# A change to a kernel

A Trainium2 kernel in raw Bass. Each change is traced through the code before it is run; then its result is given, and at the end why.

## The inputs

From the reference program:

~~~python
kernel_name = 'mk_conv_attn_hybrid_d2_conv_nchw128_r2_8d187c'
~~~

The reference program's inputs, by name, type and shape:

~~~text
x: float32 [4, 64, 32, 32]
L0_conv_gamma: float32 [64]
L0_conv_beta: float32 [64]
L0_conv_W_in: float32 [256, 64]
L0_conv_conv_w: float32 [128, 1, 4]
L0_conv_conv_b: float32 [128]
L0_conv_W_x: float32 [36, 128]
L0_conv_W_dt: float32 [128, 4]
L0_conv_b_dt: float32 [128]
L0_conv_A_log: float32 [128, 16]
L0_conv_D_skip: float32 [128]
L0_conv_W_out: float32 [64, 128]
L0_conv_W_p: float32 [64, 64]
L0_conv_b_p: float32 [64]
L0_conv_s1: float32 [1]
L0_conv_s2: float32 [1]
L1_attn_Wq: float32 [64, 64]
L1_attn_Wk: float32 [64, 64]
L1_attn_Wv: float32 [64, 64]
L1_ffn_ffn_w1: float32 [33, 19, 64, 256]
L1_ffn_ffn_b1: float32 [33, 19, 256]
L1_ffn_ffn_w2: float32 [33, 19, 256, 64]
L1_ffn_ffn_b2: float32 [33, 19, 64]
L1_ffn_wq: float32 [33, 19, 64, 64]
L1_ffn_wk: float32 [33, 19, 64, 64]
L1_ffn_wv: float32 [33, 19, 64, 64]
L1_ffn_wo: float32 [33, 19, 64, 64]
L1_ffn_attn_mask: bool [33, 19]
L1_ffn_ffn_mask: bool [33, 19]
~~~

## The kernel

This version passes the check below. Parts that the changes do not touch are left out, as marked.

~~~python
import concourse.bass as bass
from concourse import mybir
from contextlib import ExitStack
FP32 = mybir.dt.float32
BF16 = mybir.dt.bfloat16
I32 = mybir.dt.int32
U32 = mybir.dt.uint32
U8 = mybir.dt.uint8
ALU = mybir.AluOpType
ACT = mybir.ActivationFunctionType
AX = mybir.AxisListType
B, C, L = 4, 64, 1024
DI, NS, DR = 128, 16, 4
NSEQ = 2 * B
NSTEP, NOPS, HID = 33, 19, 256
XW = L + 4
HALF = 512
T2C = 2 * L
VW = 66
EPS = 1e-5
SCALE = float(C) ** -0.5
IDN, PAIR, CEN, MEAN, CAUS, SELV, IOTA = 0, 128, 256, 384, 512, 640, 672
CONSTW = IOTA + 72
MASKW = -(-NSTEP * NOPS // 4)
def atleast(eng, sem, value):
    if not isinstance(value, int) or value > 0:
        eng.wait_ge(sem, value)
def settle(eng, sem, value, passed):
    eng.wait_ge(sem, value)
    eng.sem_inc(passed, 1)
def build_prepare(nc, w, inp):
    ctx = ExitStack()
    with ctx:
        def sb(name, shape, dt=FP32):
            return ctx.enter_context(nc.sbuf_tensor(name, shape, dt))
        def sem(name):
            return ctx.enter_context(nc.semaphore(name))
# ... lines 38 to 41 left out
        NCA, NCB, NG, NBC, NDT, NO, NP, NQ, NK, NV, NX = range(11)
# ... lines 43 to 54 left out
        pw = [ctx.enter_context(nc.psum_tensor(f"pw{i}", [128, HALF], FP32)) for i in range(2)]
        pg = pw[0]
        pd = [ctx.enter_context(nc.psum_tensor(f"pd_{i}", [128, L], FP32)) for i in range(2)]
        pv = ctx.enter_context(nc.psum_tensor("pv", [128, L], FP32))
# ... lines 59 to 73 left out
        def _(sp):
            xd = inp["x"].rearrange("b c h w -> c b (h w)")
            sp.dma_start(xx[0:C, :].rearrange("c (b t) -> c b t", b=B), xd).then_inc(x_in, 16)
            xg = inp["x"].rearrange("b (g j) h w -> j g b (h w)", j=8)
            for j in range(8):
                sp.dma_start(xx[C + 8 * j:C + 8 * j + 8, :].rearrange("g (b t) -> g b t", b=B),
                             xg[j, :, :, :]).then_inc(x_in, 16)
            sp.dma_start(win[:, :, :], inp["W_in"].rearrange("(j d) c -> d j c", j=2)).then_inc(w_in, 16)
            sp.dma_start(conv_w[:, :], inp["conv_w"].rearrange("d a k -> d (a k)")).then_inc(w_in, 16)
            for half in range(2):
                sp.dma_start(w["gam"][C * half:C * half + C, :], inp["gamma"].rearrange("(c a) -> c a", a=1)).then_inc(w_in, 16)
                sp.dma_start(w["bet"][C * half:C * half + C, :], inp["beta"].rearrange("(c a) -> c a", a=1)).then_inc(w_in, 16)
            for r in range(2):
                sp.dma_start(w["xst"][C * r:C * r + C, :].rearrange("c (p t) -> c p t", p=2),
                             inp["x"].rearrange("(p r) c h w -> r c p (h w)", r=2)[r, :, :, :]).then_inc(xst_in, 16)
            sp.wait_ge(xst_in, 32)
        @block.gpsimd
        def _(pool):
            nc.gpsimd.memset(nat[:, :, :], 0.0).then_inc(zeroed, 1)
            nc.gpsimd.memset(w["eps"][:, :], EPS).then_inc(zeroed, 1)
            nc.gpsimd.memset(w["xs"][:, :], 0.0).then_inc(zeroed, 1)
            pool.wait_ge(zeroed, 1)
            for i, name in ((0, "s1"), (1, "s2")):
                pool.dma_start(w["scol"][:, i:i + 1], inp[name].rearrange("(a c) -> a c", a=1).broadcast_to((128, 1))).then_inc(pool_w_in, 16)
            pool.dma_start(mask_words[:, 0, :], inp["attn_mask"].rearrange("(a w) -> a w", a=1)).then_inc(pool_w_in, 16)
            pool.dma_start(mask_words[:, 1, :], inp["ffn_mask"].rearrange("(a w) -> a w", a=1)).then_inc(pool_w_in, 16)
            for r in range(2):
                s = slice(C * r, C * r + C)
                for slot, name in ((NP, "W_p"), (NQ, "Wq"), (NK, "Wk"), (NV, "Wv")):
                    pool.dma_start(nat[s, slot, s], inp[name]).then_inc(pool_w_in, 16)
                pool.dma_start(w["bp"][s, :], inp["b_p"].rearrange("(c a) -> c a", a=1)).then_inc(pool_w_in, 16)
            n = NSTEP * NOPS
            nc.gpsimd.memset(w["code"][:, n:], 1000.0).then_inc(code_chain, 1)
            pool.wait_ge(cst_in, 16)
            pool.wait_ge(pool_w_in, 16 * 14)
            nc.gpsimd.tensor_copy(flags[:, :, :], mask_bytes[:, :, 0:NSTEP * NOPS]).then_inc(code_chain, 1)
            pool.wait_ge(code_chain, 2)
            nc.gpsimd.tensor_scalar(flags[:, 1, :], flags[:, 1, :], 2.0, None, ALU.mult).then_inc(code_chain, 1)
            pool.wait_ge(code_chain, 3)
            nc.gpsimd.tensor_tensor(flags[:, 0, :], flags[:, 0, :], flags[:, 1, :], ALU.add).then_inc(code_chain, 1)
            pool.wait_ge(code_chain, 4)
            nc.gpsimd.tensor_scalar(flags[:, 1, :], flags[:, 0, :], 0.0, 1000.0, ALU.is_equal, ALU.mult).then_inc(code_chain, 1)
            pool.wait_ge(code_chain, 5)
            nc.gpsimd.tensor_tensor(flags[:, 0, :], flags[:, 0, :], flags[:, 1, :], ALU.add).then_inc(code_chain, 1)
            pool.wait_ge(code_chain, 6)
            nc.gpsimd.tensor_tensor(w["code"][:, 0:n].rearrange("a (b o) -> a b o", o=NOPS),
                                    flags[:, 0, :].rearrange("a (b o) -> a b o", o=NOPS),
                                    cst[0:1, IOTA:IOTA + NSTEP].unsqueeze(2).broadcast_to((1, NSTEP, NOPS)), ALU.add).then_inc(code_chain, 1)
        @block.scalar
        def _(act):
            act.dma_start(cst[:, :], inp["consts"]).then_inc(cst_in, 16)
            act.wait_ge(zeroed, 1)
            for j, row in ((0, 0), (2, 64), (3, 96), (1, 32)):
                act.dma_start(nat[row:row + 32, NBC, :], inp["W_x"][DR:DR + 32, :]).then_inc(act_w_in, 16)
            act.dma_start(nat[0:DR, NX, :], inp["W_x"][0:DR, :]).then_inc(act_w_in, 16)
            act.dma_start(nat[:, NDT, 0:DR], inp["W_dt"]).then_inc(act_w_in, 16)
            act.dma_start(nat[0:C, NO, :], inp["W_out"]).then_inc(act_w_in, 16)
            act.dma_start(a_log[:, :], inp["A_log"]).then_inc(act_w_in, 16)
            act.dma_start(w["cb"][:, :], inp["conv_b"].rearrange("(d a) -> d a", a=1)).then_inc(act_w_in, 16)
            act.dma_start(w["bdt"][:, :], inp["b_dt"].rearrange("(d a) -> d a", a=1)).then_inc(act_w_in, 16)
            act.dma_start(w["dsk"][:, :], inp["D_skip"].rearrange("(d a) -> d a", a=1)).then_inc(act_w_in, 16)
            act.wait_ge(gn_chain, 4)
            act.wait_ge(zeroed, 2)
            nc.scalar.activation(gdev[:, :], gdev[:, :], ACT.Ln, bias=w["eps"][:, :]).then_inc(gsd_done, 1)
            act.wait_ge(gsd_done, 1)
            nc.scalar.activation(grs[:, :], gdev[:, :], ACT.Exp, scale=-0.5).then_inc(grs_done, 1)
            def square(b):
                act.wait_ge(dev_done, b + 1)
                atleast(act, var_done, b - 1)
                nc.scalar.activation(sq[b % 2][:, :], pd[b % 2][:, :], ACT.Square).then_inc(sq_done, 1)
            def log(b):
                act.wait_ge(var_done, b + 1)
                nc.scalar.activation(sd[b][:, :], pv[:, :], ACT.Ln, bias=w["eps"][:, :]).then_inc(sd_done, 1)
            square(0)
            for b in range(B):
                if b + 1 < B:
                    square(b + 1)
                log(b)
            act.wait_ge(act_w_in, 16 * 11)
            nc.scalar.activation(a_log[:, :], a_log[:, :], ACT.Exp).then_inc(a_exp, 1)
            act.wait_ge(sd_done, B)
            nc.scalar.activation(sd[0][:, :], sd[0][:, :], ACT.Exp, scale=-0.5).then_inc(rs_done, 1)
            act.wait_ge(w_in, 16 * 6)
            act.wait_ge(zeroed, 3)
            for b in range(B):
                if b + 1 < B:
                    nc.scalar.activation(sd[b + 1][:, :], sd[b + 1][:, :], ACT.Exp, scale=-0.5).then_inc(rs_done, 1)
                act.wait_ge(zt_done, b + 1)
                plain, shuffled = b * XW, (B + b) * XW
                nc.scalar.activation(w["xs"][C:128, plain + 4:plain + 4 + L], zt[b][0:C, :], ACT.Identity,
                                     bias=w["bet"][0:C, :], scale=w["gam"][0:C, :])
                nc.scalar.activation(w["xs"][0:C, shuffled + 3:shuffled + 3 + L], zt[b][C:128, :], ACT.Identity,
                                     bias=w["bet"][C:128, :], scale=w["gam"][C:128, :]).then_inc(act_x, 1)
# ... lines 167 to 189 left out
            def group_normed(b):
                atleast(dve, dev_done, b - 1)
                nc.vector.tensor_scalar(z0[b % 2][:, :], xx[:, b * L:(b + 1) * L], gstat[:, 0, b:b + 1], grs[:, b:b + 1],
                                        ALU.subtract, ALU.mult).then_inc(z0_done, 1)
            def keep(b):
                dve.wait_ge(sq_done, b + 1)
                nc.vector.tensor_copy(zt[b][:, :], pd[b % 2][:, :]).then_inc(dev_out, 1)
# ... lines 197 to 200 left out
                if b + 2 < B:
                    group_normed(b + 2)
            dve.wait_ge(w_in, 16 * 6)
            dve.wait_ge(zeroed, 1)
            for slot, lo, hi in ((NCA, 3, 2), (NCB, 1, 0)):
                for part, tap in ((0, lo), (1, hi)):
                    nc.vector.tensor_scalar(nat[:, slot, C * part:C * part + C], win[:, 0, :],
                                            conv_w[:, tap:tap + 1], None, ALU.mult).then_inc(scaled, 1)
            nc.vector.tensor_copy(nat[:, NG, 0:C], win[:, 1, :]).then_inc(scaled, 1)
            def turned_out(n):
                slot, to, by = turns[n]
                dve.wait_ge(turned, n + 1)
                nc.vector.tensor_scalar(to[:, :], pw[n % 2][:, 0:128], by, None, ALU.mult).then_inc(weight_out, 1)
            dve.wait_ge(zeroed, 3)
            for b in range(B):
                turned_out(2 * b)
                turned_out(2 * b + 1)
                if turns[2 * b][1] is wpT:
                    dve.wait_ge(weight_out, 2 * b + 1)
                    nc.vector.tensor_scalar(wpg[:, :], wpT[:, :], w["gam"][:, :], None, ALU.mult).then_inc(wpg_done, 1)
                dve.wait_ge(rs_done, b + 1)
                dve.wait_ge(dev_out, b + 1)
                nc.vector.tensor_tensor(zt[b][:, :], zt[b][:, :], sd[b][:, :], ALU.mult).then_inc(zt_done, 1)
                dve.wait_ge(zt_done, b + 1)
                plain, shuffled = b * XW, (B + b) * XW
                nc.vector.tensor_scalar(w["xs"][0:C, plain + 3:plain + 3 + L], zt[b][0:C, :], w["gam"][0:C, :],
                                        w["bet"][0:C, :], ALU.mult, ALU.add).then_inc(dve_x, 1)
                nc.vector.tensor_scalar(w["xs"][C:128, shuffled + 4:shuffled + 4 + L], zt[b][C:128, :], w["gam"][C:128, :],
                                        w["bet"][C:128, :], ALU.mult, ALU.add).then_inc(dve_x, 1)
            turned_out(8)
            turned_out(9)
            dve.wait_ge(turned, len(turns) + 1)
            nc.vector.tensor_scalar(w["wdt"][:, :], pw[0][:, 0:128], 0.5, None, ALU.mult).then_inc(weight_out, 1)
            dve.wait_ge(wp_centred, 1)
            nc.vector.tensor_copy(w["wp"][:, :], pd[0][:, 0:128])
            nc.vector.tensor_tensor(w["bp"][:, :], w["bp"][:, :], pd[0][:, 128:129], ALU.add)
            dve.wait_ge(a_exp, 1)
            nc.vector.tensor_scalar(w["aneg"][:, :], a_log[:, :], -1.0, None, ALU.mult)
            nc.vector.tensor_scalar(w["hcb"][:, :], w["cb"][:, :], 0.5, None, ALU.mult)
        @block.tensor
        def _(pe):
            pe.wait_ge(cst_in, 16)
            pe.wait_ge(aggr_done, B)
            nc.tensor.matmul(pg[:, 0:2 * B], cst[:, PAIR:PAIR + 128], mv[:, :, :].rearrange("p b s -> p (b s)"),
                             start=True, stop=True).then_inc(pair_done, 1)
            def deviations(b):
                pe.wait_ge(z0_done, b + 1)
                atleast(pe, dev_out, b - 1)
                atleast(pe, sq_done, b - 1)
                for h in range(2):
                    last = nc.tensor.matmul(pd[b % 2][:, h * HALF:(h + 1) * HALF], cst[:, CEN:CEN + 128],
                                            z0[b % 2][:, h * HALF:(h + 1) * HALF], start=True, stop=True)
                last.then_inc(dev_done, 1)
            def variances(b):
                pe.wait_ge(sq_done, b + 1)
                atleast(pe, sd_done, b)
                for h in range(2):
                    last = nc.tensor.matmul(pv[:, h * HALF:(h + 1) * HALF], cst[:, MEAN:MEAN + 128],
                                            sq[b % 2][:, h * HALF:(h + 1) * HALF], start=True, stop=True)
                last.then_inc(var_done, 1)
            deviations(0)
            for b in range(B):
                if b + 1 < B:
                    deviations(b + 1)
                variances(b)
            pe.wait_ge(scaled, 5)
            pe.wait_ge(act_w_in, 16 * 11)
            pe.wait_ge(pool_w_in, 16 * 14)
            for n, (slot, _, _) in enumerate(turns):
                atleast(pe, weight_out, n - 1)
                nc.tensor.transpose(pw[n % 2][:, 0:128], nat[:, slot, :], cst[:, IDN:IDN + 128]).then_inc(turned, 1)
            pe.wait_ge(wpg_done, 1)
            nc.tensor.matmul(pd[0][:, 0:128], cst[:, CEN:CEN + 128], wpg[:, :], start=True, stop=True)
            nc.tensor.matmul(pd[0][:, 128:129], wpT[:, :], w["bet"][:, :], start=True, stop=True).then_inc(wp_centred, 1)
            pe.wait_ge(weight_out, len(turns))
            nc.tensor.matmul(pw[0][:, 0:128], nat[:, NX, :], wdtT[:, :], start=True, stop=True).then_inc(turned, 1)
def build_scan(nc, w, inp):
    ctx = ExitStack()
    with ctx:
        def sb(name, shape, dt=FP32):
            return ctx.enter_context(nc.sbuf_tensor(name, shape, dt))
        def ps(name, shape):
            return ctx.enter_context(nc.psum_tensor(name, shape, FP32))
        def sem(name):
            return ctx.enter_context(nc.semaphore(name))
        u2 = [sb(f"u2_{i}", [DI, L]) for i in range(2)]
        gate = [sb(f"gate_{i}", [DI, L]) for i in range(2)]
        dt = [sb(f"dt_{i}", [DI, L]) for i in range(2)]
        dtu = [sb(f"dtu_{i}", [DI, L]) for i in range(2)]
        bc3 = [sb(f"bc3_{i}", [128, L], BF16) for i in range(2)]
        yg = [sb(f"yg_{i}", [DI, L]) for i in range(2)]
        da = [sb(f"da_{i}", [DI, L]) for i in range(2)]
        cc = [sb(f"cc_{i}", [DI, L]) for i in range(2)]
        hh = [sb(f"hh_{i}", [DI, L]) for i in range(2)]
        hc = [sb(f"hc_{i}", [DI, L]) for i in range(2)]
        th, xb = sb("th", [DI, L]), sb("xb", [DI, L])
        th2, xb2 = sb("th2", [DI, L]), sb("xb2", [DI, L])
        ex, one = sb("ex", [DI, L]), sb("one", [DI, L])
        ln, rl = sb("ln", [DI, L]), sb("rl", [DI, L])
        rest, yt = sb("rest", [128, L]), sb("yt", [DI, L])
        pb = [ps(f"pb_{i}", [DI, L]) for i in range(2)]
        pc = ps("pc", [DI, HALF])
        px = ps("px", [128, HALF])
        py = ps("py", [DI, L])
        b_full, c_full, c_out = sem("b_full"), sem("c_full"), sem("c_out")
        dbu_done, da_done, scan_done = sem("dbu_done"), sem("da_done"), sem("scan_done")
        hc_done, hc_used, y_free, yg_done = sem("hc_done"), sem("hc_used"), sem("y_free"), sem("yg_done")
        px_full, px_free = sem("px_full"), sem("px_free")
        u_done, g_done, e_done, one_done, lost_done, part_done, l_done, dt_done, dtu_done = (
            sem("u_done"), sem("g_done"), sem("e_done"), sem("one_done"), sem("lost_done"), sem("part_done"),
            sem("l_done"), sem("dt_done"), sem("dtu_done"))
        bc1_done, bc_chain = sem("bc1_done"), sem("bc_chain")
        xm_done, stacked = sem("xm_done"), sem("stacked")
        res_scaled, res_added, ysum_done, act_passed = sem("res_scaled"), sem("res_added"), sem("ysum_done"), sem("act_passed")
        res2 = sb("res2", [128, HALF])
        BC_OPS = 3
        PIECES = 8
        ident, xs = w["cst"][:, IDN:IDN + 128], w["xs"]
        def half(h):
            return slice(h * HALF, (h + 1) * HALF)
        def use(q, piece, out_before):
            return PIECES * q + piece + 2 * out_before
        def kinds(q):
            return (0, 2, 3, 1) if isinstance(q, int) and q == 0 else (0, 1, 2, 3)
        def place(q, kind, h):
            return 2 * kinds(q).index(kind) + h
        def bank(q, piece):
            return pc if isinstance(q, int) and q == 0 and piece % 2 else px
        block = ctx.enter_context(nc.Block())
        pool_passed = sem("pool_passed")
        def pe_piece(pe, q, b, s, out_before, piece):
            kind, h, par = kinds(q)[piece // 2], piece % 2, s
            k = use(q, piece, out_before)
            early = isinstance(q, int) and q == 0
            px = bank(q, piece)
            atleast(pe, px_free, k - 1 if early and kinds(q)[(piece - 1) // 2] != 3 else k)
            at = (s * B + b) * XW + h * HALF
            if kind == 0:
                nc.tensor.matmul(px[:, :], w["wca"][:, :], xs[:, bass.ds(at + 3, HALF)], start=True, stop=False)
                last = nc.tensor.matmul(px[:, :], w["wcb"][:, :], xs[:, bass.ds(at + 1, HALF)], start=False, stop=True)
            elif kind == 1:
                last = nc.tensor.matmul(px[:, :], w["wg"][:, :], xs[:, bass.ds(at + 3, HALF)], start=True, stop=True)
            else:
                pe.wait_ge(u_done, 2 * q + h + 1)
                last = nc.tensor.matmul(px[:, :], (w["wdt"] if kind == 2 else w["wbc"])[:, :], u2[par][:, half(h)],
                                        start=True, stop=True)
            last.then_inc(px_full, 1)
        def pe_b(pe, u, n, par, q):
            if n == 0:
                pe.wait_ge(bc_chain, BC_OPS * (q + 1))
            atleast(pe, scan_done, u - 1)
            for h in range(2):
                last = nc.tensor.matmul(pb[n % 2][:, half(h)], w["sel"][:, n, :], bc3[par][:, half(h)], start=True, stop=True)
            last.then_inc(b_full, 1)
        def pe_c(pe, u, n, par, h):
            atleast(pe, c_out, 2 * u + h)
            if isinstance(u, int) and u == 0 and h == 0:
                pe.wait_ge(px_free, PIECES)
            nc.tensor.matmul(pc[:, :], w["sel"][:, NS + n, :], bc3[par][:, half(h)], start=True, stop=True).then_inc(c_full, 1)
        def pe_sum(pe, u, n, q, h):
            if h == 0:
                pe.wait_ge(hc_done, u + 1)
            if n == 0:
                atleast(pe, y_free, 2 * q - 1 + h)
            nc.tensor.matmul(py[:, half(h)], ident, hc[n % 2][:, half(h)], start=(n == 0), stop=(n == NS - 1)).then_inc(hc_used, 1)
        def pe_out(pe, b, h, k):
            atleast(pe, px_free, k)
            pe.wait_ge(ysum_done, b + 1)
            pe.wait_ge(res_added, 2 * b + 2)
            nc.tensor.matmul(px[:, :], w["wo"][:, :], yg[0][:, half(h)], start=True, stop=False)
            nc.tensor.matmul(px[:, :], ident, w["xm"][:, bass.ds(b * L + h * HALF, HALF)], start=False, stop=True).then_inc(px_full, 1)
        def pe_last_out(pe, b, k):
            pe.wait_ge(px_free, k)
            pe.wait_ge(c_out, 2 * NS * NSEQ)
            pe.wait_ge(res_added, 2 * b + 2)
            pe.wait_ge(yg_done, 2 * b + 1)
            for h, bank in ((0, px), (1, pc)):
                nc.tensor.matmul(bank[:, :], ident, w["xm"][:, b * L + h * HALF:b * L + (h + 1) * HALF], start=True, stop=False)
                nc.tensor.matmul(bank[:, :], w["wo"][:, :], yg[0][:, half(h)], start=False, stop=False)
            for h, bank in ((0, px), (1, pc)):
                pe.wait_ge(yg_done, 2 * b + 2 + h)
                nc.tensor.matmul(bank[:, :], w["wo"][:, :], yg[1][:, half(h)], start=False, stop=True).then_inc(px_full, 1)
        def pe_units(pe, b, s, first=False, nxt=None, out=None):
            q, par = 2 * b + s, s
            for n in range(NS):
                u = NS * q + n
                m = (n - 2) % NS
                late = not (first and n < 2)
                pe_c(pe, u, n, par, 0)
                if late:
                    pe_sum(pe, u - 2, m, q if n >= 2 else q - 1, 0)
                if n < NS - 1:
                    pe_b(pe, u + 1, n + 1, par, q)
                elif nxt:
                    pe_b(pe, u + 1, 0, nxt[1], q + 1)
                pe_c(pe, u, n, par, 1)
                if late:
                    pe_sum(pe, u - 2, m, q if n >= 2 else q - 1, 1)
                if nxt and 1 <= n <= PIECES:
                    pe_piece(pe, 2 * nxt[0] + nxt[1], *nxt, n - 1)
                if out and n in (9, 10):
                    pe_out(pe, out[0], n - 9, out[1] + n - 9)
        @block.tensor
        def _(pe):
            for piece in range(PIECES):
                pe_piece(pe, 0, 0, 0, 0, piece)
            pe_b(pe, 0, 0, 0, 0)
            pe_units(pe, 0, 0, first=True, nxt=(0, 1, 0))
            with pe.Fori(0, B - 1) as b:
                pe_units(pe, b, 1, nxt=(b + 1, 0, b))
                pe_units(pe, b + 1, 0, nxt=(b + 1, 1, b), out=(b, use(2 * b + 4, 0, b)))
            b = B - 1
            pe_units(pe, b, 1)
            u = NS * NSEQ
            for back in (2, 1):
                for h in range(2):
                    pe_sum(pe, u - back, NS - back, NSEQ - 1, h)
            pe_last_out(pe, b, use(NSEQ, 0, b))
        def act_piece(act, q, par, out_before, piece):
            kind, h = kinds(q)[piece // 2], piece % 2
            px = bank(q, piece)
            k = use(q, piece, out_before)
            act.wait_ge(px_full, k + 1)
            if kind == 0:
                atleast(act, u_done, 2 * q + h - 1)
                nc.scalar.activation(th[:, half(h)], px[:, :], ACT.Tanh, bias=w["hcb"][:, :], scale=0.5)
                nc.scalar.activation(xb[:, half(h)], px[:, :], ACT.Identity, bias=w["cb"][:, :]).then_inc(px_free, 1)
            elif kind == 1:
                atleast(act, g_done, 2 * q + h - 1)
                nc.scalar.activation(th2[:, half(h)], px[:, :], ACT.Tanh, scale=0.5)
                nc.scalar.activation(xb2[:, half(h)], px[:, :], ACT.Identity).then_inc(px_free, 1)
            elif kind == 2:
                atleast(act, dt_done, q)
                nc.scalar.activation(ex[:, half(h)], px[:, :], ACT.Abs, bias=w["bdt"][:, :])
                nc.scalar.activation(rl[:, half(h)], px[:, :], ACT.Relu, bias=w["bdt"][:, :]).then_inc(px_free, 1)
            else:
                nc.scalar.activation(bc3[par][:, half(h)], px[:, :], ACT.Copy).then_inc(bc1_done, 1)
        def act_one(act, q, out_before, h):
            act.wait_ge(px_free, use(q, place(q, 2, h), out_before) + 1)
            nc.scalar.activation(ex[:, half(h)], ex[:, half(h)], ACT.Exp, scale=-1.0).then_inc(e_done, 1)
            act.wait_ge(e_done, 2 * q + h + 1)
            nc.scalar.activation(one[:, half(h)], ex[:, half(h)], ACT.Identity, bias=1.0).then_inc(one_done, 1)
        def act_ln(act, q):
            act.wait_ge(one_done, 2 * q + 2)
            nc.scalar.activation(ln[:, :], one[:, :], ACT.Ln).then_inc(l_done, 1)
        def act_exp(act, u, n, par, q):
            if n == 0:
                act.wait_ge(dt_done, q + 1)
            atleast(act, scan_done, u - 1)
            nc.scalar.activation(da[n % 2][:, :], dt[par][:, :], ACT.Exp, scale=w["aneg"][:, n:n + 1]).then_inc(da_done, 1)
        def act_c(act, u, n, h):
            act.wait_ge(c_full, 2 * u + h + 1)
            if h == 0:
                atleast(act, hc_done, u - 1)
            nc.scalar.activation(cc[n % 2][:, half(h)], pc[:, :], ACT.Copy).then_inc(c_out, 1)
        def act_out(act, b, h, k, bank=px):
            if isinstance(k, int):
                act.wait_ge(px_full, k + 1)
            else:
                settle(act, px_full, k + 1, act_passed)
            nc.scalar.activation(w["xm"][0:C, bass.ds(b * L + h * HALF, HALF)], bank[0:C, :], ACT.Copy).then_inc(px_free, 1)
        def act_residual(act, b, h):
            if h:
                settle(act, res_added, 2 * b + h, act_passed)
            for i, to in ((0, w["xm"][:, bass.ds(b * L + h * HALF, HALF)]), (1, res2[:, :])):
                last = nc.scalar.activation(to, xs[:, bass.ds((i * B + b) * XW + 3 + h * HALF, HALF)], ACT.Copy,
                                            scale=w["scol"][:, i:i + 1])
            last.then_inc(res_scaled, 1)
        def act_units(act, b, s, nxt=None, out=None):
            q, par = 2 * b + s, s
            for n in range(NS):
                u = NS * q + n
                act_c(act, u, n, 0)
                if nxt and 2 <= n <= PIECES + 1:
                    act_piece(act, 2 * nxt[0] + nxt[1], nxt[1], nxt[2], n - 2)
                if out and n in (10, 11):
                    act_out(act, out[0], n - 10, out[1] + n - 10)
                if s == 1 and n in (12, 14):
                    act_residual(act, b, (n - 12) // 2)
                act_c(act, u, n, 1)
                if n < NS - 1:
                    act_exp(act, u + 1, n + 1, par, q)
                elif nxt:
                    act_exp(act, u + 1, 0, nxt[1], q + 1)
                if nxt and n in (6, 7):
                    act_one(act, 2 * nxt[0] + nxt[1], nxt[2], n - 6)
                if nxt and n == 10:
                    act_ln(act, 2 * nxt[0] + nxt[1])
        @block.scalar
        def _(act):
            for piece in range(PIECES):
                if piece == 6:
                    act_ln(act, 0)
                act_piece(act, 0, 0, 0, piece)
                if piece in (2, 3):
                    act_one(act, 0, 0, piece - 2)
            act_exp(act, 0, 0, 0, 0)
            act_units(act, 0, 0, nxt=(0, 1, 0))
            with act.Fori(0, B - 1) as b:
                act_units(act, b, 1, nxt=(b + 1, 0, b))
                act_units(act, b + 1, 0, nxt=(b + 1, 1, b), out=(b, use(2 * b + 4, 0, b)))
            b = B - 1
            act_units(act, b, 1)
            for h in range(2):
                act_out(act, b, h, use(NSEQ, 0, b) + h, (px, pc)[h])
            act.drain().then_inc(xm_done, 1)
        def dve_piece(dve, q, par, out_before, piece):
            kind, h = kinds(q)[piece // 2], piece % 2
            px = bank(q, piece)
            k = use(q, piece, out_before)
            if kind == 0:
                dve.wait_ge(px_free, k + 1)
                atleast(dve, yg_done, q - 1)
                nc.vector.scalar_tensor_tensor(u2[par][:, half(h)], th[:, half(h)], 1.0, xb[:, half(h)],
                                               ALU.add, ALU.mult).then_inc(u_done, 1)
            elif kind == 1:
                dve.wait_ge(px_free, k + 1)
                atleast(dve, yg_done, q - 1)
                nc.vector.scalar_tensor_tensor(gate[par][:, half(h)], th2[:, half(h)], 1.0, xb2[:, half(h)],
                                               ALU.add, ALU.mult).then_inc(g_done, 1)
            elif kind == 3:
                dve.wait_ge(bc1_done, 2 * q + h + 1)
                if h == 0:
                    atleast(dve, bc_chain, BC_OPS * q)
                nc.vector.tensor_tensor(rest[64:128, half(h)], px[64:128, :], bc3[par][64:128, half(h)],
                                        ALU.subtract).then_inc(px_free, 1)
        def dve_lost(dve, q):
            dve.wait_ge(one_done, 2 * q + 2)
            nc.vector.scalar_tensor_tensor(ex[:, :], one[:, :], 1.0, ex[:, :], ALU.subtract, ALU.subtract).then_inc(lost_done, 1)
        def dve_parts(dve, q, par, out_before):
            dve.wait_ge(px_free, use(q, place(q, 3, 1), out_before) + 1)
            base = BC_OPS * q
            nc.vector.tensor_copy(bc3[par][64:128, :], rest[64:128, :]).then_inc(bc_chain, 1)
            dve.wait_ge(bc_chain, base + 1)
            nc.vector.tensor_tensor(rest[96:128, :], rest[96:128, :], bc3[par][96:128, :], ALU.subtract).then_inc(bc_chain, 1)
            dve.wait_ge(bc_chain, base + 2)
            nc.vector.tensor_copy(bc3[par][96:128, :], rest[96:128, :]).then_inc(bc_chain, 1)
        def dve_dt(dve, q, par):
            dve.wait_ge(l_done, q + 1)
            dve.wait_ge(part_done, q + 1)
            atleast(dve, da_done, NS * (q - 1))
            nc.vector.tensor_tensor(dt[par][:, :], ln[:, :], rl[:, :], ALU.add).then_inc(dt_done, 1)
        def dve_dtu(dve, q, par):
            dve.wait_ge(dt_done, q + 1)
            atleast(dve, dbu_done, NS * (q - 1))
            nc.vector.tensor_tensor(dtu[par][:, :], dt[par][:, :], u2[par][:, :], ALU.mult).then_inc(dtu_done, 1)
        def dve_unit(dve, u, n, par, q):
            dve.wait_ge(b_full, u + 1)
            if n == 0:
                dve.wait_ge(dtu_done, q + 1)
            nc.vector.tensor_tensor(pb[n % 2][:, :], pb[n % 2][:, :], dtu[par][:, :], ALU.mult).then_inc(dbu_done, 1)
            dve.wait_ge(da_done, u + 1)
            dve.wait_ge(dbu_done, u + 1)
            atleast(dve, hc_done, u - 1)
            nc.vector.tensor_tensor_scan(hh[n % 2][:, :], da[n % 2][:, :], pb[n % 2][:, :], 0.0,
                                         ALU.mult, ALU.add).then_inc(scan_done, 1)
        def dve_y(dve, q, s, h):
            dve.wait_ge(hc_used, 2 * NS * (q + 1) - 1 + h)
            if h == 0:
                atleast(dve, yg_done, q)
            nc.vector.scalar_tensor_tensor(yt[:, half(h)], u2[s][:, half(h)], w["dsk"][:, :], py[:, half(h)],
                                           ALU.mult, ALU.add).then_inc(y_free, 1)
        def dve_units(dve, b, s, nxt=None, prev=None):
            q, par = 2 * b + s, s
            for n in range(NS):
                u = NS * q + n
                if prev and n == 2:
                    for h in range(2):
                        dve_y(dve, q - 1, prev[1], h)
                dve_unit(dve, u, n, par, q)
                if nxt:
                    qn = 2 * nxt[0] + nxt[1]
                    if 3 <= n <= 6:
                        dve_piece(dve, qn, nxt[1], nxt[2], n - 3)
                    if n in (8, 9):
                        dve_piece(dve, qn, nxt[1], nxt[2], n - 2)
                    if n == 8:
                        dve_lost(dve, qn)
                    if n == 10:
                        dve_parts(dve, qn, nxt[1], nxt[2])
                    if n == 12:
                        dve_dt(dve, qn, nxt[1])
                    if n == 13:
                        dve_dtu(dve, qn, nxt[1])
        @block.vector
        def _(dve):
            for piece in range(PIECES - 2):
                dve_piece(dve, 0, 0, 0, piece)
                if piece == 3:
                    dve_lost(dve, 0)
            dve_parts(dve, 0, 0, 0)
            dve_dt(dve, 0, 0)
            dve_dtu(dve, 0, 0)
            for piece in (PIECES - 2, PIECES - 1):
                dve_piece(dve, 0, 0, 0, piece)
            dve_units(dve, 0, 0, nxt=(0, 1, 0))
            with dve.Fori(0, B - 1) as b:
                dve_units(dve, b, 1, nxt=(b + 1, 0, b), prev=(b, 0))
                dve_units(dve, b + 1, 0, nxt=(b + 1, 1, b), prev=(b, 1))
            b = B - 1
            dve_units(dve, b, 1, prev=(b, 0))
            for h in range(2):
                dve_y(dve, NSEQ - 1, 1, h)
                dve.wait_ge(y_free, 2 * NSEQ - 1 + h)
                nc.vector.tensor_tensor(yg[1][:, half(h)], yt[:, half(h)], gate[1][:, half(h)], ALU.mult).then_inc(yg_done, 1)
        def pool_hc(pool, u, n):
            pool.wait_ge(scan_done, u + 1)
            pool.wait_ge(c_out, 2 * u + 2)
            atleast(pool, hc_used, 2 * (u - 1))
            nc.gpsimd.tensor_tensor(hc[n % 2][:, :], hh[n % 2][:, :], cc[n % 2][:, :], ALU.mult).then_inc(hc_done, 1)
        def pool_dt(pool, q):
            settle(pool, lost_done, q + 1, pool_passed)
            nc.gpsimd.tensor_tensor(rl[:, :], rl[:, :], ex[:, :], ALU.subtract).then_inc(part_done, 1)
        def pool_gate(pool, q, s, b):
            pool.wait_ge(y_free, 2 * q + 2)
            atleast(pool, px_free, use(2 * b + 2, 0, b - 1) + 2 if not isinstance(b, int) or b > 0 else 0)
            nc.gpsimd.tensor_tensor(yg[s][:, :], yt[:, :], gate[s][:, :], ALU.mult).then_inc(yg_done, 1)
        def pool_ysum(pool, q):
            pool.wait_ge(yg_done, q + 1)
            nc.gpsimd.tensor_tensor(yg[0][:, :], yg[0][:, :], yg[1][:, :], ALU.add).then_inc(ysum_done, 1)
        def pool_residual(pool, b, h):
            settle(pool, res_scaled, 2 * b + h + 1, pool_passed)
            at = w["xm"][:, bass.ds(b * L + h * HALF, HALF)]
            nc.gpsimd.tensor_tensor(at, at, res2[:, :], ALU.add).then_inc(res_added, 1)
        def pool_units(pool, b, s, nxt=None, prev=None):
            q = 2 * b + s
            for n in range(NS):
                pool_hc(pool, NS * q + n, n)
                if prev and n == 2:
                    pool_gate(pool, q - 1, prev[1], prev[0])
                if prev and n == 5 and prev[1] == 1:
                    pool_ysum(pool, q - 1)
                if nxt and n == 8:
                    pool_dt(pool, 2 * nxt[0] + nxt[1])
                if s == 1 and n in (12, 14):
                    pool_residual(pool, b, (n - 12) // 2)
        @block.gpsimd
        def _(pool):
            pool_dt(pool, 0)
            pool_units(pool, 0, 0, nxt=(0, 1, 0))
            with pool.Fori(0, B - 1) as b:
                pool_units(pool, b, 1, nxt=(b + 1, 0, b), prev=(b, 0))
                pool_units(pool, b + 1, 0, nxt=(b + 1, 1, b), prev=(b, 1))
            pool_units(pool, B - 1, 1, prev=(B - 1, 0))
        @block.sync
        def _(sp):
            xm = w["xm"][0:C, :].rearrange("c (p r t) -> c r p t", p=2, r=2)
            xm2 = w["xm2"][:, :].rearrange("c (p t) -> c p t", p=2)
            sp.wait_ge(px_free, use(2 * B, 0, B - 2) + 2)
            sp.dma_start(xm2[0:C, :, :], xm[:, 0, :, :]).then_inc(stacked, 16)
            sp.dma_start(xm2[C:128, 0, :], xm[:, 1, 0, :]).then_inc(stacked, 16)
            sp.wait_ge(xm_done, 1)
            sp.dma_start(xm2[C:128, 1, :], xm[:, 1, 1, :]).then_inc(stacked, 16)
            sp.wait_ge(stacked, 48)
class Attention:
    GRP = T2C // 128
    def __init__(self, nc, ctx, w, causal):
        tag = "l1_" if causal else "ex_"
        def sb(name, shape):
            return ctx.enter_context(nc.sbuf_tensor(tag + name, shape, FP32))
        def ps(name, shape):
            return ctx.enter_context(nc.psum_tensor(tag + name, shape, FP32))
        self.nc, self.w, self.causal = nc, w, causal
        self.qt, self.kt = sb("qt", [128, T2C]), sb("kt", [128, T2C])
        self.vv = sb("vv", [128, self.GRP, 2, VW])
        self.qs = [sb(f"qs_{r}", [128, 128]) for r in range(2)]
        self.p = [sb(f"p_{r}", [128, L]) for r in range(2)]
        self.pts = [sb(f"pts_{r}", [128, L]) for r in range(2)]
        self.o2 = sb("o2", [128, 2, C])
        self.mx, self.nm, self.rc = sb("mx", [128, 2]), sb("nm", [128, 2]), sb("rc", [128, 2])
        self.s = [ps(f"s_{r}", [128, L]) for r in range(2)]
        self.pt = [ps(f"pt_{j}", [128, HALF]) for j in range(2)]
        self.ob = [ps(f"ob_{r}", [128, HALF]) for r in range(2)]
        names = ("at_zero", "qk_full", "q_out", "k_out", "v_full", "v_out0", "v_out1", "qs_ready", "s_full", "mx_done",
                 "nm_done", "p_done", "tr0", "tr1", "pt0_out", "pt1_out", "o_full", "rc_done", "o_out", "ot_full", "ot_out")
        self.passed = ctx.enter_context(nc.semaphore(tag + "passed"))
        (self.at_zero, self.qk_full, self.q_out, self.k_out, self.v_full, self.v_out0, self.v_out1, self.qs_ready,
         self.s_full, self.mx_done, self.nm_done, self.p_done, self.tr0, self.tr1, self.pt0_out, self.pt1_out,
         self.o_full, self.rc_done, self.o_out, self.ot_full, self.ot_out) = (
            ctx.enter_context(nc.semaphore(tag + name)) for name in names)
    def before(self, eng, sem, k, g, value):
        if not (isinstance(g, int) and g == 0 and (self.causal is False or value <= 0)):
            atleast(eng, sem, value)
    def blocks(self, i):
        return i + 1 if self.causal else L // 128
    def seconds(self, k, g, i, r):
        if not self.causal:
            return 2 * self.GRP * k + 2 * g + r
        return (g - i) + 2 * (i - 4) + r
# ... lines 690 to 719 left out
    def values(self, m):
        return self.vv[:, 4 * m:4 * m + 4, :, :].rearrange("p g r c -> p (g r) c")[:, :, 0:C]
# ... lines 722 to 745 left out
    def pe_turn(self, pe, k, g, i, r):
        nc, t, n = self.nc, 2 * (self.GRP * k + g) + r, self.blocks(i)
        pe.wait_ge(self.p_done, t + 1)
        if isinstance(k, int) and isinstance(g, int) and k == 0 and g == 0 and r == 0:
            pe.wait_ge(self.k_out, 4)
        for j in range(min(n, 4)):
# ... lines 752 to 780 left out
    def pe_group(self, pe, k, g, i, p, prev):
        for r in range(2):
            self.pe_scores(pe, k, g, i, p, r)
            if prev:
                self.pe_values(pe, k, prev[0], prev[1], prev[2], r)
            if r == 0 and prev:
                self.pe_turn(pe, k, prev[0], prev[1], 1)
            if r == 1:
# ... lines 789 to 819 left out
    def dve_group(self, dve, k, g, i, prev, finish):
        for r in range(2):
            self.dve_max(dve, k, g, i, r)
            if prev:
                self.dve_output(dve, k, prev[0], r)
            if r == 0 and prev:
                self.dve_turned(dve, k, prev[0], prev[1], 1)
            if r == 1:
# ... lines 828 to 859 left out
    def pool_group(self, pool, k, g):
        nc = self.nc
        for r in range(2):
            t = 2 * (self.GRP * k + g) + r
            self.before(pool, self.s_full, k, g, t - 1)
            if not (isinstance(t, int) and t == 0):
                settle(pool, self.qs_ready, t, self.passed)
            rows = slice(C * r, C * r + C)
# ... lines 868 to 893 left out
    def act_all(self, act, k):
        self.each(act, lambda g, i, p, prev: self.act_group(act, k, g, i, prev), lambda g, i, p: self.act_turned(act, k, g, i, 1))
    def dve_all(self, dve, k, finish):
        self.each(dve, lambda g, i, p, prev: self.dve_group(dve, k, g, i, prev, finish),
                  lambda g, i, p: self.dve_tail(dve, k, g, i, finish))
# ... lines 899 to 903 left out
def build_attend(nc, w, inp):
    ctx = ExitStack()
    with ctx:
        def sb(name, shape):
            return ctx.enter_context(nc.sbuf_tensor(name, shape, FP32))
        def sem(name):
            return ctx.enter_context(nc.semaphore(name))
# ... lines 911 to 915 left out
        NCH = T2C // HALF
        def col(c):
            return slice(c * HALF, (c + 1) * HALF)
        dev_at = [at.s[0][:, 0:HALF], at.s[0][:, HALF:L], at.ob[0][:, :], at.ob[1][:, :]]
        var_at = [at.s[1][:, 0:HALF], at.s[1][:, HALF:L], at.pt[0][:, :], at.pt[1][:, :]]
        def pe_norm(pe, call, src, ready, after=None):
# ... lines 922 to 948 left out
        def _(pool):
            at.prepare_pool(pool)
            pool.wait_ge(at.at_zero, 3)
            at.pool_all(pool, 0)
        @block.tensor
        def _(pe):
            def project():
                for c in range(NCH):
                    nc.tensor.matmul(dev_at[c], w["wp"][:, :], w["xm2"][:, col(c)], start=True, stop=True).then_inc(wp_full, 1)
            pe_norm(pe, 0, w["xm2"], lambda eng, c: None, project)
            pe_norm(pe, 1, t1, lambda eng, c: eng.wait_ge(t1_done, c + 1))
            at.pe_project(pe, 0, zq, lambda eng, c: eng.wait_ge(ln_z, NCH + c + 1), w["wq1"], w["wk1"], w["wv1"])
            at.pe_all(pe, 0)
            pe_norm(pe, 2, w["t2"], lambda eng, c: eng.wait_ge(at.ot_out, at.GRP))
        @block.scalar
        def _(act):
            act_norm(act, 0)
            act_norm(act, 1)
            at.act_project(act, 0)
            at.act_all(act, 0)
            act_norm(act, 2)
        @block.vector
        def _(dve):
            for c in range(NCH):
                dve.wait_ge(ln_rs, c + 1)
                dve.wait_ge(wp_full, c + 1)
                nc.vector.tensor_tensor(za[:, col(c)], dev_at[c], sd[:, col(c)], ALU.mult).then_inc(ln_z, 1)
                dve.wait_ge(ln_z, c + 1)
                nc.vector.scalar_tensor_tensor(t1[:, col(c)], za[:, col(c)], w["bp"][:, :], w["xst"][:, col(c)],
                                               ALU.add, ALU.add).then_inc(t1_done, 1)
            dve_norm(dve, 1, zq)
            at.dve_project(dve, 0)
            def finish(eng, k, g):
                eng.wait_ge(at.ot_full, g + 1)
                nc.vector.tensor_tensor(w["t2"][:, bass.ds(g * 128, 128)], at.ob[1][:, 256:384], t1[:, bass.ds(g * 128, 128)],
                                        ALU.add).then_inc(at.ot_out, 1)
            at.dve_all(dve, 0, finish)
            dve_norm(dve, 2, w["h"])
def build_experts(nc, w, inp, out):
    ctx = ExitStack()
    with ctx:
        def sb(name, shape, dt=FP32):
            return ctx.enter_context(nc.sbuf_tensor(name, shape, dt))
        def sem(name):
            return ctx.enter_context(nc.semaphore(name))
# ... lines 994 to 1008 left out
        NCH, GRP = T2C // HALF, Attention.GRP
        ATT_LOADS, HID_LOADS, FFN_LOADS = 8 * 16, 3 * 16, 4 * 16
        RUNS = (4, 3, 3)
        PICK = 9
        def col(c):
            return slice(c * HALF, (c + 1) * HALF)
# ... lines 1015 to 1051 left out
        def _(sp):
            def attend(k, kf, e):
                settle(sp, h_att, NCH * k, passed)
                for i, name in enumerate(("wq", "wk", "wv", "wo")):
                    src = inp[name].rearrange("b o i j -> i (b o) j")[:, bass.ds(e, 1), :].rearrange("i a j -> i (a j)")
                    for r in range(2):
                        s = slice(C * r, C * r + C)
                        sp.dma_start(wa[i][s, s], src).then_inc(att_loaded, 16)
            def feed(k, ka, e, j, b):
                settle(sp, h_ffn, NCH * k, passed)
                s1 = inp["ffn_w1"].rearrange("b o i j -> i (b o) j")[:, bass.ds(e, 1), :].rearrange("i a j -> i (a j)")
                for r in range(2):
                    sp.dma_start(w1[r][C * r:C * r + C, :], s1).then_inc(hid_loaded, 16)
                sb1 = inp["ffn_b1"].rearrange("b o (m i) -> i m (b o)", m=2)[:, :, bass.ds(e, 1)]
                sp.dma_start(b1[:, :].unsqueeze(2), sb1, allow_slow_non_contiguous=True).then_inc(hid_loaded, 16)
                s2 = inp["ffn_w2"].rearrange("b o (m i) j -> i (b o) m j", m=2)[:, bass.ds(e, 1), :, :].rearrange("i a m j -> i (a m) j")
                for r in range(2):
                    sp.dma_start(w2[r][:, :, C * r:C * r + C], s2).then_inc(ffn_loaded, 16)
                sb2 = inp["ffn_b2"].rearrange("b o i -> i (b o)")[:, bass.ds(e, 1)]
                for r in range(2):
                    sp.dma_start(b2[C * r:C * r + C, :], sb2).then_inc(ffn_loaded, 16)
            sp.wait_ge(zeroed, 8)
            run(sp, attend, feed)
            dst = out.rearrange("(p r) c h w -> r c p (h w)", r=2)
            for p in range(2):
                sp.wait_ge(added, 2 * p + 2)
                for r in range(2):
                    sp.dma_start(dst[r, :, p, :], yy[C * r:C * r + C, p * L:(p + 1) * L]).then_inc(stored, 16)
            sp.wait_ge(stored, 4 * 16)
        @block.gpsimd
        def _(pool):
            for t in wa:
                nc.gpsimd.memset(t[:, :], 0.0).then_inc(zeroed, 1)
            for t in w1:
                nc.gpsimd.memset(t[:, :], 0.0).then_inc(zeroed, 1)
            for t in w2:
                nc.gpsimd.memset(t[:, :, :], 0.0).then_inc(zeroed, 1)
            at.prepare_pool(pool)
            pool.wait_ge(at.at_zero, 3)
            run(pool, lambda k, kf, e: at.pool_all(pool, k), lambda k, ka, e, j, b: None)
        @block.tensor
        def _(pe):
            def attend(k, kf, e):
                pe.wait_ge(att_loaded, ATT_LOADS * k + ATT_LOADS)
                pe.wait_ge(h_ffn, NCH * kf)
                at.pe_project(pe, k, h, lambda eng, c: None, wa[0], wa[1], wa[2])
                at.pe_all(pe, k)
                for c in range(NCH):
                    pe.wait_ge(at.ot_out, GRP * k + 4 * c + 4)
                    if c >= 2:
                        pe.wait_ge(h_att, NCH * k + c - 1)
                    nc.tensor.matmul(at.pt[c % 2][:, :], wa[3][:, :], yy[:, col(c)], start=True, stop=True).then_inc(wo_full, 1)
            def hidden(k, c):
                for r in range(2):
                    for m, used in ((0, zh_act), (1, zh_dve)):
                        if c:
                            pe.wait_ge(used, 2 * (NCH * k + c - 1) + r + 1)
                        nc.tensor.matmul(at.s[r][:, col(m)], w1[r][:, 128 * m:128 * m + 128], h[:, col(c)],
                                         start=True, stop=True).then_inc(z1_full, 1)
            def feed(k, ka, e, j, b):
                pe.wait_ge(hid_loaded, HID_LOADS * k + HID_LOADS)
                pe.wait_ge(h_ffn, NCH * k)
                pe.wait_ge(h_att, NCH * ka)
                hidden(k, 0)
                for c in range(NCH):
                    if c + 1 < NCH:
                        hidden(k, c + 1)
                    if c == 0:
                        pe.wait_ge(ffn_loaded, FFN_LOADS * k + FFN_LOADS)
                    pe.wait_ge(zh_act, 2 * (NCH * k + c) + 2)
                    pe.wait_ge(zh_dve, 2 * (NCH * k + c) + 2)
                    if c >= 2:
                        pe.wait_ge(h_ffn, NCH * k + c - 1)
                    for n, (r, m) in enumerate(((0, 0), (0, 1), (1, 0), (1, 1))):
                        last = nc.tensor.matmul(at.pt[c % 2][:, :], w2[r][:, m, :], zh[r][m][:, :],
                                                start=(n == 0), stop=(n == 3))
                    last.then_inc(z2_full, 1)
                    if c == 1:
                        pe.wait_ge(h_ffn, NCH * k + 1)
                        turn_row()
            def turn_row():
                nc.tensor.transpose(at.ob[0][:, 0:128], h[:, 0:128], w["cst"][:, IDN:IDN + 128]).then_inc(row_full, 1)
            def select(j, ka, b):
                pe.wait_ge(h_att, NCH * ka)
                turn_row()
            turn_row()
            run(pe, attend, feed, select)
        @block.scalar
        def _(act):
            def attend(k, kf, e):
                at.act_project(act, k)
                at.act_all(act, k)
            def feed(k, ka, e, j, b):
                for c in range(NCH):
                    for r in range(2):
                        act.wait_ge(z1_full, 4 * (NCH * k + c) + 2 * r + 1)
                        if r == 0:
                            act.wait_ge(z2_full, NCH * k + c)
                        nc.scalar.activation(zh[r][0][:, :], at.s[r][:, col(0)], ACT.Relu, bias=b1[:, 0:1]).then_inc(zh_act, 1)
            run(act, attend, feed)
        @block.vector
        def _(dve):
            def finish(eng, k, g):
                n = GRP * k + g
                eng.wait_ge(at.ot_full, n + 1)
                nc.vector.tensor_scalar(yy[:, bass.ds(g * 128, 128)], at.ob[1][:, 256:384], 1.0, None, ALU.mult).then_inc(at.ot_out, 1)
            def attend(k, kf, e):
                at.dve_project(dve, k)
                at.dve_all(dve, k, finish)
                for c in range(NCH):
                    dve.wait_ge(wo_full, NCH * k + c + 1)
                    nc.vector.tensor_copy(h[:, col(c)], at.pt[c % 2][:, :]).then_inc(h_att, 1)
            def feed(k, ka, e, j, b):
                for c in range(NCH):
                    for r in range(2):
                        dve.wait_ge(z1_full, 4 * (NCH * k + c) + 2 * r + 2)
                        if r == 0:
                            dve.wait_ge(z2_full, NCH * k + c)
                        nc.vector.tensor_scalar(zh[r][1][:, :], at.s[r][:, col(1)], b1[:, 1:2], 0.0, ALU.add, ALU.max).then_inc(zh_dve, 1)
                    if c == 2:
                        write_word(j, b)
                    dve.wait_ge(z2_full, NCH * k + c + 1)
                    nc.vector.tensor_scalar(h[:, col(c)], at.pt[c % 2][:, :], b2[:, :], None, ALU.add).then_inc(h_ffn, 1)
                    if c == 1:
                        argmax(j)
            def argmax(j):
                base = PICK * j
                dve.wait_ge(row_full, j + 1)
                nc.vector.tensor_copy(row[:, 0:NOPS], at.ob[0][0:1, 0:NOPS]).then_inc(pick, 1)
                settle(dve, pick, base + 1, passed)
                nc.vector.max(top[:, :], row[:, 0:NOPS]).then_inc(pick, 1)
                settle(dve, pick, base + 2, passed)
                nc.vector.max_index(idx[:, :], top[:, :], row[:, 0:NOPS]).then_inc(pick, 1)
            def write_word(j, b):
                base = PICK * j
                settle(dve, pick, base + 3, passed)
                op = dve.value_load(idx[0:1, 0:1], min_val=0, max_val=NOPS - 1)
                at_step = (b + 1) * NOPS + op
                nc.vector.tensor_reduce(nxt[:, :], w["code"][0:1, bass.DynSlice(at_step, NSTEP, NOPS)], AX.X, ALU.min).then_inc(pick, 1)
                dve.wait_ge(pick, base + 4)
                nc.vector.tensor_copy(nxt_i[:, :], nxt[:, :]).then_inc(pick, 1)
                dve.wait_ge(pick, base + 5)
                atleast(dve, word_read, 5 * j)
                nc.vector.tensor_scalar(word[:, 0:1], nxt_i[:, :], 2, None, ALU.arith_shift_right).then_inc(pick, 1)
                nc.vector.tensor_scalar(word[:, 1:2], nxt_i[:, :], 1, None, ALU.bitwise_and).then_inc(pick, 1)
                nc.vector.tensor_scalar(word[:, 2:3], nxt_i[:, :], 1, 1, ALU.arith_shift_right, ALU.bitwise_and).then_inc(pick, 1)
                nc.vector.tensor_copy(word[:, 3:4], idx[:, 0:1]).then_inc(pick, 1)
                dve.wait_ge(pick, base + PICK)
                dve.sem_inc(word_done, 1)
            def select(j, ka, b):
                argmax(j)
                write_word(j, b)
            def end(ka, kf):
                settle(dve, h_att, NCH * ka, passed)
                settle(dve, h_ffn, NCH * kf, passed)
                for c in range(NCH):
                    nc.vector.tensor_tensor(yy[:, col(c)], w["t2"][:, col(c)], h[:, col(c)], ALU.add).then_inc(added, 1)
            select(0, 0, -1)
            run(dve, attend, feed, select, end)
INPUTS = {"x": "x", "gamma": "L0_conv_gamma", "beta": "L0_conv_beta", "W_in": "L0_conv_W_in",
# ... lines 1212 to 1218 left out
def program(nc, inp, out):
    ctx = ExitStack()
    with ctx:
# ... lines 1222 to 1227 left out
        w = {name: ctx.enter_context(nc.sbuf_tensor("w_" + name, shape, FP32)) for name, shape in shapes.items()}
        with ExitStack() as scans:
            for name, shape in scan_only.items():
                w[name] = scans.enter_context(nc.sbuf_tensor("w_" + name, shape, FP32))
            w["sel"] = scans.enter_context(nc.sbuf_tensor("w_sel", [128, 32, 128], BF16))
            build_prepare(nc, w, inp)
            with nc.sbuf_tensor("w_xm", [128, B * L], FP32) as w["xm"]:
                build_scan(nc, w, inp)
        w["t2"] = ctx.enter_context(nc.sbuf_tensor("w_t2", [128, T2C], FP32))
        w["h"] = ctx.enter_context(nc.sbuf_tensor("w_h", [128, T2C], FP32))
# ... lines 1238 to 1254 left out
def kernel(**inputs):
# ... lines 1256 to 1266 left out
    for name, a in arrays.items():
        inp[name[3:]] = nc.dram_tensor(name, a.shape, mybir.dt.from_np(a.dtype), kind="ExternalInput").ap()
    out = nc.dram_tensor("out", (B, C, 32, 32), FP32, kind="ExternalOutput").ap()
# ... lines 1270 to 1273 left out
~~~

## The check

Each version is built for the chip and then run in the instruction-level simulator with its race detector on. The run must end, and the outputs must be finite and agree with the reference within bounds. A version can fail by a data race, a semaphore race, a deadlock, NaN or inf, wrong values, a read of memory that it has not written, or a refusal by the build. The simulator fills memory that was never written with NaN and refuses most reads of bytes that still belong to an earlier tile. The race detector takes semaphore waits and drains, with what follows from them, as order. Queue order serves between TensorE's matmuls and transposes, except in the row-tile case below; on another engine it does not order a compute instruction's write after an earlier compute instruction's read, whatever the distance. It also counts as data races, when nothing orders them, two engines on one PSUM bank and 32-partition quadrant, reads included; two matmuls from different row tiles of one tiling mode into one bank and quadrant; and two Pool instructions in which different Q7 cores both read or both write the same 16 partitions, the cores being counted from each operand's start partition. A wait on an engine's compute instruction covers its earlier compute instructions. Most reads of SBUF or PSUM bytes last written under another tensor's name are refused, padding included.

## Change 1, to the kernel above

~~~diff
--- before.py
+++ after.py
@@ -473,8 +473,8 @@
                 act_c(act, u, n, 0)
                 if nxt and 2 <= n <= PIECES + 1:
                     act_piece(act, 2 * nxt[0] + nxt[1], nxt[1], nxt[2], n - 2)
-                if out and n in (10, 11):
-                    act_out(act, out[0], n - 10, out[1] + n - 10)
+                if out and n in (11, 12):
+                    act_out(act, out[0], n - 11, out[1] + n - 11)
                 if s == 1 and n in (12, 14):
                     act_residual(act, b, (n - 12) // 2)
                 act_c(act, u, n, 1)
~~~

### Trace

1. The diff has one hunk, in `act_units`. The guard for `act_out` moves from `n in (10, 11)` to `n in (11, 12)`, and both index terms move with it, so h is still 0 then 1 and k is still `out[1]` then `out[1] + 1`. It touches ScalarE reads of the bank `px`, writes of `w["xm"][0:C, ...]`, the wait on `px_full` (through `settle`) and the increment of `px_free`. No shape, buffer or bank changes. TensorE's side, `if out and n in (9, 10): pe_out(...)`, is unchanged.

2. Where is `out` passed? Only in `act_units(act, b + 1, 0, nxt=(b + 1, 1, b), out=(b, use(2 * b + 4, 0, b)))`, inside the Fori, with s = 0. `act_residual` needs s == 1, so n = 12 never holds both calls. That overlap closes on the guard `if s == 1 and n in (12, 14)`.

3. Count for the first trip, b = 0: q = 2*(0+1)+0 = 2 and u = 32 + n. `use(4, 0, 0)` = 8*4 + 0 + 0 = 32, so `out[1]` = 32. The next sequence is 3, whose pieces take k = 24..31 at TensorE n = 1..8.
   - Each piece gives one `px_free`: kinds 0, 1 and 2 from ScalarE, kind 3 from `dve_piece`.
   - With all pieces of sequences 0 to 3 released, `px_free` = 32.

4. TensorE at n = 9 runs `pe_out(pe, 0, 0, 32)`: `atleast(pe, px_free, 32)` is met once piece 31 is released. ScalarE reaches `act_piece` for pieces 6 and 7 at its n = 8 and 9, and VectorE takes them at its n = 8 and 9. `ysum_done` >= 1 comes from Pool's n = 5 in this same unit group, and `res_added` >= 2 from the preceding s = 1 group. Those waits close. The second matmul raises `px_full` to 33.

5. TensorE at n = 10, u = 42, in program order: `pe_c(.., 0)`, `pe_sum`, `pe_b` for 43, `pe_c(.., 1)`, `pe_sum`, then `pe_out(pe, 0, 1, 33)`. Its first line waits for `px_free` >= 33. By step 3 the total is 32 without an output release. The 33rd increment can come only from `act_out` with h = 0. The pieces of sequence 4 begin in the next trip's s = 1 group, behind this wait on TensorE's queue, so they cannot supply it.

6. Does ScalarE reach `act_out(.., 0, 32)` without further help from TensorE?
   - Old order: n = 10 runs `act_c(act, 42, 10, 0)`, which waits for `c_full` >= 85, then `act_out`. TensorE issues the 85th C matmul at the start of its n = 10, before the blocked `pe_out`. That order makes progress.
   - New order: ScalarE at n = 10 does `act_c` for h = 0 and h = 1 (`c_full` 85 and 86), `act_exp` for 43 and `act_ln` for sequence 3, with no output copy. At n = 11 the first statement is `act_c(act, 43, 11, 0)`, with `act.wait_ge(c_full, 2 * u + h + 1)` = 87. Only after that comes `act_out`.

7. Who gives `c_full` = 87? Each `pe_c` gives one: units 0 to 42 give 86 in all. The 87th is `pe_c(pe, 43, 11, 0)`, the first call of TensorE's n = 11. That stands after `pe_out(pe, 0, 1, 33)` on the same engine, whose wait blocks the queue. Hence TensorE holds at `px_free` >= 33 (value 32), and ScalarE holds at `c_full` >= 87 (value 86). Neither producer lies before the other's wait.

8. Can another engine break the cycle? VectorE increments `px_free` only in kind 3 pieces, all counted in the 32. Pool and sync only wait on it. `c_full` has only `pe_c` as producer. The cycle stands.

9. Could the preamble hide this? `act_units(act, 0, 0, nxt=(0, 1, 0))` has no `out`, and neither does the s = 1 group, so the run gets through those and arrives at the first trip's s = 0 group. A middle trip, b = 1, repeats it: k = 8*6+2 = 50, the second output waits for 51, while ScalarE n = 11 of q = 4 (u = 75) waits for `c_full` 151 against 150. Last trip b = 2: k = 68, the wait is for 69, and ScalarE waits for 215 against 214. The epilogue's direct `act_out` calls are unchanged.

10. Other hazards of the later copy: the read of `px` stays behind `settle(act, px_full, k + 1, ...)`, and the next write of `px` stays behind `px_free`, so delay adds no unordered access there. The finding is the mutual wait of step 7, met on every schedule in loop trip 0. The forecast is that the run stalls with TensorE at `px_free` 33 and ScalarE at `c_full` 87.

Verdict before the run: it deadlocks (chance of passing: 2 in 100).

### Result

The version deadlocked.

~~~text
DeadlockException: Deadlock detected!
simulate(): machine quiescent with 6 timeline(s) still parked — deadlock:
  Core 0: PE waits for ACT, ACT waits for PE.
  The program has branches, so an instruction said to be still to come may never run.
  Core 0: PE is stuck at I-1209 (EventSemaphore, just before kernel.py:370): px_free (Sem142) is 32 and must be >= 33. ACT I-1733 (Activation, kernel.py:427) adds 1 on each pass of its loop, and ACT is stuck in that loop at I-2336; 19 more instructions would add to it.
  Core 0: ACT is stuck at I-2336 (EventSemaphore, just before kernel.py:455): c_full (Sem132) is 86 and must be >= 87. PE I-560 (Matmult, kernel.py:359) adds 1 on each pass of its loop, and PE is stuck in that loop at I-1209; 95 more instructions would add to it.
  Core 0: DVE is stuck at I-3111 (TensorTensor, kernel.py:551): b_full (Sem131) is 44 and must be >= 45. PE I-567 (Matmult, kernel.py:353) adds 1 on each pass of its loop, and PE is stuck in that loop at I-1209; 46 more instructions would add to it.
  Core 0: SP is stuck at I-3813 (DMACopy, kernel.py:650): px_free (Sem142) is 32 and must be >= 70. ACT I-1733 (Activation, kernel.py:427) adds 1 on each pass of its loop, and ACT is stuck in that loop at I-2336; 19 more instructions would add to it.
  Core 0: PL is stuck at I-3693 (EventSemaphore, just before kernel.py:610): c_out (Sem133) is 86 and must be >= 88. ACT I-1685 (Activation, kernel.py:455) adds 1 on each pass of its loop, and ACT is stuck in that loop at I-2336; 95 more instructions would add to it.
~~~

## Trying a fix

Step 7 found it: TensorE holds at `px_free` 32 of 33, ScalarE at `c_full` 86 of 87, as the PE and ACT lines report. TensorE needs the 87th C matmul before its second output wait, so `pe_out` should also move one unit later.

~~~diff
--- before.py
+++ after.py
@@ -399,6 +399,6 @@
                 if nxt and 1 <= n <= PIECES:
                     pe_piece(pe, 2 * nxt[0] + nxt[1], *nxt, n - 1)
-                if out and n in (9, 10):
-                    pe_out(pe, out[0], n - 9, out[1] + n - 9)
+                if out and n in (10, 11):
+                    pe_out(pe, out[0], n - 10, out[1] + n - 10)
         @block.tensor
         def _(pe):
~~~

TensorE now issues `c_full` 87 and 88 before waiting for `px_free` 33. ScalarE's `act_out` at n = 11 needs 87 and the first output's `px_full` 33. The second output follows at n = 11 and is copied at n = 12. Counts and bank use stay. `pool_gate` still waits for 34 before rewriting `yg[0]`. The remaining risk is an ordering outside this pair; it looks small. Chance of passing: 95 in 100.

The patched version passed the check.

The pass confirms that this order of `pe_out` and `act_out` gets through all three loop trips and the epilogue with matching outputs; the patched version was not run on a chip. The patch cures the cycle, adds no wait and keeps both copies at n = 11 and 12. It gives up issuing the output matmuls at n = 9 and 10. Placing `act_out` ahead of `act_c(act, u, n, 0)` is another place to mend, untested.

## Why change 1 failed

The deciding rule comes from the code: each engine runs its own stream in order, and the producer that each wait needs stands behind the other engine's wait. Before the change, the last C matmul that ScalarE waited for ahead of `act_out` at n = 10 was the one that raises `c_full` to 85, which TensorE issues ahead of its second `pe_out`. A chip would hang too (not run); the Trainium skill's page on debugging hangs names unsatisfiable semaphore waits as a cause.

The trace in hindsight. The forecast was right. Steps 5 to 7 decided it, and step 8 closed the other producers; the message confirms both waits. Recounted for later trips, step 9 holds: 50 and 51 with 151 against 150 for b = 1, 68 and 69 with 215 against 214 for b = 2. The failing version never reached those trips; the patched version ran through them. No step rested on left-out lines.

To carry over. When one engine's semaphore release moves later in its stream, list the waits that now precede it, and check that their producers do not stand, directly or through a third engine's waits, behind another engine's wait for that same release.
